# A change to a kernel

A Trainium2 kernel in Tile. Each change is traced through the code before it is run; then its result is given, and at the end why.

## The inputs

The reference program's inputs, by name, type and shape:

~~~text
x: float32 [8, 512, 32, 32]
L0_conv_gn_w: float32 [512]
L0_conv_gn_b: float32 [512]
L0_conv_qkv_w: float32 [1536, 512]
L0_conv_qkv_b: float32 [1536]
L0_conv_proj_w: float32 [512, 512]
L0_conv_proj_b: float32 [512]
L1_conv_gn_w: float32 [512]
L1_conv_gn_b: float32 [512]
L1_conv_wq: float32 [512, 512]
L1_conv_bq: float32 [512]
L1_conv_wk: float32 [512, 512]
L1_conv_bk: float32 [512]
L1_conv_wv: float32 [512, 512]
L1_conv_bv: float32 [512]
L1_conv_wp: float32 [512, 512]
L1_conv_bp: float32 [512]
~~~

## The kernel

This version passes the check below. Parts that the changes do not touch are left out, as marked.

~~~python
import math
from contextlib import ExitStack
import concourse.bass as bass
import concourse.tile as tile
from concourse import bass_isa, mybir
from concourse._compat import with_exitstack
from concourse.masks import make_identity
F32 = mybir.dt.float32
F32R = mybir.dt.float32r
BF = mybir.dt.bfloat16
F16 = mybir.dt.float16
I32 = mybir.dt.int32
# ... lines 13 to 15 left out
P = 128
B, C, HH, WW = 8, 512, 32, 32
T = HH * WW
CC = C // P
NT = T // P
NH = T // 512
# ... lines 22 to 36 left out
V_GN0W, V_GN0B, V_PB0, V_GN1W, V_GN1B, V_BQ, V_BK, V_BP, V_BV, V_QKB = range(0, 40, 4)
V_HB = V_QKB + 2 * PAIRS
V_N = V_HB + HEADS
WP0, WQ1, WK1, WV1, WP1, NQ1, NK1, NV1 = range(8)
# ... lines 41 to 50 left out
):
    nc = tc.nc
    PSUM = bass.MemoryType.PSUM
    class InOrder:
# ... lines 55 to 74 left out
        def do(self, cost, work, ready=None):
            if InOrder.planned:
                ready = pe.t + 0.25 if ready is None else ready
                self.fill(ready)
                self.t = max(self.t, ready) + cost
            work()
            return self.t
        def later(self, name, cost, work, ready=0.0, within=30.0):
            if InOrder.planned:
                self.chores.append((name, cost, work, max(ready, pe.t), pe.t + within))
            else:
                work()
# ... lines 87 to 109 left out
        def settle(self, what):
            while True:
                i = next((i for i, c in enumerate(self.chores) if c[0] == what), None)
                if i is None:
                    return
                self.begin(i)
    dve, act, pe = InOrder(nc.vector), InOrder(nc.scalar), InOrder(nc.tensor)
    def elements(n):
        return 0.21 + n * 0.957e-3
    def chore():
        dve.fill(pe.t)
    def awaits(t):
        pe.t = max(pe.t, t + 0.1)
    x_v = x.rearrange("b (cc p) h w -> b p cc (h w)", p=P)
    out_v = out.rearrange("b (cc p) h w -> b p cc (h w)", p=P)
    const = ctx.enter_context(tc.tile_pool(name="const", bufs=1))
    small = ctx.enter_context(tc.tile_pool(name="small", bufs=4))
    dram = ctx.enter_context(tc.tile_pool(name="dram", bufs=1, space=bass.MemoryType.DRAM))
    vec = const.tile([P, V_N], F32, name="vec")
# ... lines 129 to 142 left out
    with tc.tile_pool(name="band", bufs=1) as band:
# ... lines 144 to 162 left out
    def stat_tiles(n, nm):
        return (
            small.tile([P, n, NH, 6], F32, tag=f"gst{n}", name=f"gst_{nm}"),
            small.tile([P, n, 2], F32, tag=f"gmv{n}", name=f"gmv_{nm}"),
        )
    def aggregate(mv, st, i):
        dve.bn_aggr(mv[:, i, :], st[:, i, :, :].rearrange("p a s -> p (a s)"))
    def norm_steps(
        src, dst, wcol, bank, nm, ccs=range(CC), fine=False, put=None, mv=None, apply=None
    ):
        n, c0 = len(ccs), ccs[0]
        put = put or (lambda hf, cost, work: work())
        if mv is None:
            st, mv = stat_tiles(n, nm)
# ... lines 177 to 183 left out
        ps = bank(f"gps_{nm}")[:, 0:n]
        mm(ps, lhsT=gavg, rhs=mv[:, :, 0], start=True, stop=True)
# ... lines 186 to 209 left out
        for hf in range(NH):
# ... lines 211 to 220 left out
        for _ in norm_steps(src, dst, wcol, bank, nm):
# ... lines 222 to 234 left out
    with ExitStack() as fast:
        wts = fast.enter_context(tc.tile_pool(name="wts", bufs=1))
        def pair_ps(name):
            return ps_s.tile([P, 2, 512], F32, tag="s", name=name)
        def av_bank(name):
            return ps_v.tile([P, 512], F32, tag="v", name=name)
        def score_bank(name):
            return pair_ps(name)[:, 0, :]
        def bank(name):
# ... lines 244 to 248 left out
        l1p = fast.enter_context(tc.tile_pool(name="l1p", bufs=1))
        wm_d = [dram.tile([P, 2, CC // 2, C // 2], F32, tag=f"wm{n}", name=f"wm_d{n}") for n in range(4)]
        x1_d = [[[dram.tile([P, 2, 512], F32, tag=f"x1_{b}_{r}_{hf}", name=f"x1_d{b}_{r}_{hf}")
# ... lines 252 to 255 left out
        cut, at = {}, 0
# ... lines 257 to 291 left out
        with tc.tile_pool(name="p1w", bufs=1) as p1w, tc.tile_pool(
            name="p1", bufs=2
        ) as p1, tc.tile_pool(name="ps_1", bufs=8, space=PSUM) as ps_1:
# ... lines 295 to 298 left out
            col = {n: 0 for n in ("qmax", "kmax", "vmax", "qmin", "kmin", "vmin")}
# ... lines 300 to 317 left out
            def split_weights(raw, g, cs):
# ... lines 319 to 321 left out
                def second():
                    dve.tensor_tensor(low, raw, high.bitcast(F32), ALU.subtract)
                    dve.scalar_tensor_tensor(
                        mix, low.bitcast(F32), -SH, high.bitcast(F32), ALU.mult, ALU.add
                    )
# ... lines 327 to 372 left out
            def three(nm, left, right):
                a, m = (one(f"{nm}_{i}") for i in range(2))
                pairs = [(left[i][cc], right[i][cc]) for i in range(2) for cc in range(CC)]
# ... lines 376 to 437 left out
            def bias(i):
# ... lines 439 to 480 left out
            def spread0(c):
                d, mean, var, root, rstd, step, off = cols0(c)
# ... lines 483 to 509 left out
            def keep(outs, isk, hf):
# ... lines 511 to 529 left out
            second = []
# ... lines 531 to 655 left out
            for b in range(B):
                for hf in range(NH):
                    if hf == 0:
                        ahead = norm(b + 1, None if b else mv1) if b + 1 < B else iter(())
                        if b == 0:
                            side = [chores(), after(4, ahead)]
                        else:
                            side = [one_by_one(split_half(b, 1)), every_second(ahead)]
# ... lines 664 to 667 left out
                    else:
# ... lines 669 to 674 left out
                        side = [ahead]
                    n = 0
                    for _ in blocks(b, hf):
# ... lines 678 to 680 left out
                        if hf == 1 and b + 1 < B and n == (4 if b else 1):
                            for _ in ahead:
                                pass
                            side = [one_by_one(split_half(b + 1, 0))]
# ... lines 685 to 712 left out
        qkp = fast.enter_context(tc.tile_pool(name="qkp", bufs=2))
        ptp = fast.enter_context(tc.tile_pool(name="ptp", bufs=4))
        partp = fast.enter_context(tc.tile_pool(name="partp", bufs=6))
        aop = fast.enter_context(tc.tile_pool(name="aop", bufs=5))
        l2p = fast.enter_context(tc.tile_pool(name="l2p", bufs=1))
# ... lines 718 to 725 left out
        QUAD = P // 4
# ... lines 727 to 735 left out
        def inverse(sm, rows, at, scratch, nm):
            act.do(0.27, lambda: act.copy(rows, sm))
# ... lines 738 to 742 left out
            def rest():
                r = rcs[:, at : at + k]
# ... lines 745 to 751 left out
        def deal(u):
            due = [i for i, (at, *_) in enumerate(dealt) if at <= u]
            if due:
                i = next((i for i in due if dealt[i][1] not in ("fold", "wa")), due[0])
                if dealt[i][1] == "load":
                    dealt.pop(i)[2]()
                    deal(u)
                    return
                dealt.pop(i)[2]()
                if dealt[i : i + 1] and dealt[i][2].__name__ == "fetch_v":
                    dealt.pop(i)[2]()
        def settle(what):
            while True:
                i = next((i for i, (_, name, _) in enumerate(dealt) if name == what), None)
                if i is None:
                    break
                dealt.pop(i)[2]()
            dve.settle(what)
        ao = {}
        CAST_BY_DMA, CAST_BY_DVE, BY_DMA, HELD = (0, 1, 4), (6,), PAIRS * NH * NT + 10, CC + 2
        def load_pair(b, j, u=None):
            nm = f"{b}_{j}"
            raws = []
            def fetch(i, src):
                if (b, j, i) == (0, 0, 2):
                    raw = aop.tile([P, NH, 512], F32, tag="ao", name="raw_first").rearrange(
# ... lines 778 to 785 left out
            def whole(raw, _, i):
# ... lines 787 to 791 left out
            vt = qkp.tile([P, NT, P], F16, tag="v", name=f"v_{nm}")
            todo = (qt, kt, vt.rearrange("p t d -> p (t d)"))
            if b == 0:
                vfs[j] = xp.tile([P, 2, 256], F32, tag="x", name=f"vf_{nm}")[:, :, 0:P]
            def quants(i):
                for n, step in enumerate((quant, quant2, *([whole] if i == 2 and b == 0 else []))):
                    name, work = "qk" if i < 2 else "qv", lambda step=step: step(raws[i], todo[i], i)
                    if u is None or InOrder.planned:
                        dve.later(name, 0.7, work, pe.t + 12.0, 45.0)
                    else:
                        at = u + (7, 9, 15)[i] + n + (8 if b and j else 0)
                        dealt.append((at, name, work))
                        if (i, n) == (0, 1):
                            dealt.append((at, "qk", fetch_v))
# ... lines 806 to 813 left out
            if u is None or InOrder.planned:
                dve.later("qk", 0.0, fetch_v)
            return qt, kt, vt
        spare = l1p.tile([P, 7, CC // 2, 256], F32, tag="g", name="spare")
        def attention():
            units = [(b, j, hf, s) for b in range(B) for j in range(PAIRS) for hf in range(NH)
                     for s in range(NT)]
            pairs = {}
            pairs[0, 0] = load_pair(0, 0)
            pts, parts, avs, sms, rss, ready, put_off = {}, {}, {}, {}, {}, {}, {}
            st_free, at_hand = [0.0, 0.0], set()
            aside = l2p.tile([P, 3, NT // 2, 256], F32, tag="vsum", name="aside")
            def scores(u):
                b, j, hf, s = units[u]
                if hf == 0 and s == 0:
                    settle("qk")
                nm = f"{b}_{j}_{hf}"
                qt, kt, _ = pairs[b, j]
                st = pair_ps(f"st_{nm}_{s}")
                if (u < 8 or u % 4 == 1) and fold_left[0] > HELD:
                    fold_step()
                awaits(st_free[-2])
                for i, r in enumerate(HALF):
                    mm(
                        st[:, i, :], lhsT=kt[r, bass.ts(s, P)],
# ... lines 839 to 844 left out
                elif u < BY_DMA and s in CAST_BY_DMA:
                    at = (u // NT * len(CAST_BY_DMA) + CAST_BY_DMA.index(s)) % 3
                    pt = spare[:, 1 + 2 * at : 3 + 2 * at].rearrange("p i k n -> p i (k n)")
                else:
                    pt = ptp.tile([P, 2, 512], F32, tag="p", name=f"pt_{nm}_{s}")
                there = act.do(
                    1.12, lambda: act.activation(pt, st, AF.Exp, scale=esc),
                    max(pe.t + 0.25, ready.get(u - 4, 0.0) + 0.1),
                )
                st_free.append(there)
                pts[u] = pt, there
            def split(u):
                b, j, hf, s = units[u]
                pt, there = pts.pop(u)
                if not InOrder.planned:
                    for v in [v for v in put_off if v < u - 2]:
                        put_off.pop(v)()
                    deal(u)
                else:
                    for v in list(put_off):
                        at_hand.add(v)
                        dve.later("sum", elements(1024), put_off.pop(v), pe.t, 9.0)
                if plain(b, s):
                    parts[u], ready[u] = pt, there
# ... lines 869 to 871 left out
                def rest():
                    dve.tensor_tensor(two[:, 1], pt, two[:, 0], ALU.subtract)
# ... lines 874 to 878 left out
                def cast(copy=act.copy):
                    at_hand.add(u)
                    copy(two[:, 0], pt)
                    done_at = act.t if copy == act.copy else there + 1.5
                    dve.later("sum", elements(1024), rest, done_at + 0.1, 9.0)
# ... lines 884 to 889 left out
                else:
                    act.later("cast", 1.02, cast, there, 7.0)
            def need(u):
                if u in put_off:
                    put_off.pop(u)()
                while u not in ready:
                    e, name = (act, "cast") if u not in at_hand else (dve, "sum")
                    e.begin(next(i for i, c in enumerate(e.chores) if c[0] == name))
            def over_keys(us):
                need(us[-1])
                awaits(ready[us[-1]])
                pe.t += 0.12
                for u in us:
# ... lines 903 to 905 left out
                    if plain(b, s):
                        for i in range(4):
                            r = slice(i * QUAD, (i + 1) * QUAD)
# ... lines 909 to 913 left out
                    for w in range(2):
                        for i in range(4):
                            r = slice(i * QUAD, (i + 1) * QUAD)
                            mm(
                                avs[b, j, hf][r, :], lhsT=pairs[b, j][2][:, s, r],
# ... lines 919 to 921 left out
            def totals(us):
                pe.t += 0.12
                for u in us:
# ... lines 925 to 929 left out
                    for n in range(4):
                        row = sms[b, j, hf][n * QUAD : (n + 1) * QUAD, :]
                        if plain(b, s):
                            mm(row, lhsT=ones[:, 0:QUAD], rhs=parts[u - 4 + n // 2 * 4][:, n % 2, :],
                               start=False, stop=True)
                        else:
                            mm(row, lhsT=ones16, rhs=parts[u][:, n // 2, n % 2, :], start=(s == 0),
                               stop=(s == NT - 1))
                    for v in (u - 4, u) if plain(b, s) else (u,):
                        del parts[v]
            def finish(b, j, hf, u):
                nm = f"{b}_{j}"
                if hf == 0:
                    if b:
                        settle("ao")
                    ao[b, j] = aop.tile([P, NH, 512], F32, tag="ao", name=f"ao_{nm}")
                    if b == 0 and j % 2 == 1:
                        rss[b, j] = kept_u[:, 0:2].rearrange("p h k n -> p h (k n)")
                    else:
                        rss[b, j] = l1p.tile([P, NH, 512], F32, tag="rs", name=f"rs_{nm}")
                aot, rs = ao[b, j], rss[b, j]
                act.do(0.6, lambda: act.copy(aot[:, hf, :], avs.pop((b, j, hf))))
                act.do(0.6, lambda: act.copy(rs[:, hf, :], sms.pop((b, j, hf))))
                if hf == 0:
                    return
                del rss[b, j]
                n = b * PAIRS + j
                apart = small.tile([P, 2, 16], F32, tag="apart", name=f"apart_{nm}")
                for w in range(2):
                    nc.sync.dma_start(
                        apart[:, w, :],
                        rs[2 * w * QUAD : 2 * (w + 1) * QUAD : QUAD].rearrange(
                            "r h (p k) -> r h p k", k=16
                        ),
# ... lines 964 to 969 stand in the diff
                    dve.reciprocal(r, r)
                    nc.sync.dma_start(rs_d[n].rearrange("r (p k) -> (r p) k", k=16), r)
                    for i, r in enumerate(HALF):
                        nc.sync.dma_start(
                            rs[r], rs_d[n][2 * i : 2 * i + 2, :].partition_broadcast(CH)
                        )
                    if InOrder.planned:
                        dve.later("ao", elements(1100), divide, dve.t + 7.0, 20.0)
                    else:
                        dealt.append((u + (20 if j < PAIRS - 1 else 13), "ao", divide))
                if InOrder.planned:
                    dve.later("ao", 0.4, spread, pe.t + 5.0, 8.0)
                else:
                    dealt.append((u + (12 if j < PAIRS - 1 else 7), "ao", spread))
            for u in (0, 2, 4):
                for i in (u, u + 1):
# ... lines 986 to 988 left out
            for u in range(0, len(units), 4):
                b, j, hf, s = units[u]
                if hf == 0 and s == 0:
                    n = b * PAIRS + j + 1
                    if n < B * PAIRS:
                        pairs[divmod(n, PAIRS)] = load_pair(*divmod(n, PAIRS), u)
                    settle("qv")
# ... lines 996 to 1015 left out
                    over_keys((u + 2, u + 3))
                    totals((u + 2, u + 3))
                else:
                    over_keys(range(u, u + 4))
                    totals(range(u, u + 4))
                    two(split, u + 6)
                    two(scores, u + 8)
                if s == NT - 4:
                    finish(b, j, hf, u)
                two(split, u + 8)
                pe.t += 0.15
                last = (j, hf, s) == (PAIRS - 1, NH - 1, NT - 4)
                yield b + last
        xts, sums, wms, wps, mvs = {}, {}, {}, {}, {}
        def load_x2(b, dma):
            xts[b] = l1p.tile([P, CC, T], F32, tag="h", name=f"h2_{b}")
# ... lines 1032 to 1039 stand in the diff
            pieces = [(wps[0][:, cc, :], w_sq[WP0][:, cc, :]) for cc in range(CC)] + [
                (xts[0][:, cc, bass.ts(hf, 512)], x_v[0, :, cc, bass.ts(hf, 512)])
                for hf in range(NH) for cc in range(CC)
            ]
            for n, (dst, src) in enumerate(pieces):
                dealt.append((u + 3 * n, "load", lambda dst=dst, src=src: tc.add_manual_dep(
                    nc.sync.dma_start(dst, src).ins, dve.last.name, IN_ORDER, reason="order"
                )))
        def wm_tiles(b):
            two = [
                ptp1.tile([P, 4, CC // 2, C // 2], F32, tag="p1", name=f"wm_{b}_{n}")
                for n in range(2)
            ]
            wms[b] = [t[:, i : i + 2] for t in two for i in (0, 2)]
            return wms[b]
# ... lines 1055 to 1062 stand in the diff
                for oc in range(CC):
                    ps = bank(f"pj_{b}_{hf}_{oc}")
                    for cc in range(CC):
                        mm(
                            ps, lhsT=wp0[:, cc, bass.ts(oc, P)], rhs=ao[b, cc][:, hf, :],
                            start=(cc == 0), stop=(cc == CC - 1),
                        )
                    xx = xts[b][:, oc, bass.ts(hf, 512)]
                    def evict():
                        dve.scalar_tensor_tensor(
                            xx, ps, vec[:, V_PB0 + oc : V_PB0 + oc + 1], xx, ALU.add, ALU.add
                        )
                        nc.sync.dma_start(x1_d[b][oc // 2][hf][:, oc % 2, :], xx)
                    def stats(oc=oc, hf=hf, xx=xx):
                        dve.bn_stats(st[:, oc, hf, :], xx)
                        if hf == NH - 1:
                            aggregate(mvs[b], st, oc)
                    dve.do(elements(550), evict)
                    dve.later("pj", 0.62 + 0.2 * hf, stats, within=4.0)
                    chore()
                if hf + 1 < NH:
                    yield -1
            settle("pj")
            for k in [k for k in ao if k[0] == b]:
                del ao[k]
        K0, K1 = slice(0, CC // 2), slice(CC // 2, CC)
        tt = dve.tensor_tensor
        def quarters(b, hf):
            return [
                xts[b][:, k, hf * 512 + i * 256 : hf * 512 + (i + 1) * 256]
                for k in (K0, K1) for i in range(2)
            ]
        def norm1(b, bank=bank):
            def at(cc, hf):
                return xts[b][:, cc, bass.ts(hf, 512)]
            def put(hf, cost, work):
                if hf == 0:
                    dve.do(cost, work)
                else:
                    dve.later("h", cost, work, within=27.0)
            def put_sum(hf, i, work):
                if hf == 0:
                    dve.later("t4" if i == 3 else "t", elements(512), work, within=10.0 + 2.0 * i)
                else:
                    put(hf, elements(512), work)
            for n, _ in enumerate(norm_steps(
# ... lines 1109 to 1114 stand in the diff
                    for hf in range(NH):
                        h11, h12, h21, h22 = quarters(b, hf)
                        t1, t2, t4 = (sums[b][:, i, hf] for i in range(3))
                        for i, args in enumerate((
                            (t1, h12, h11), (t2, h22, t1), (h12, h22, h12), (t4, h21, t2)
                        )):
                            put_sum(hf, i, lambda args=args: tt(*args, ALU.subtract))
                yield
        def inverse1(b, hf, acc):
            nm = f"l1_{b}_{hf}"
            sm = row_sums([acc[:, bass.ts(i, P)] for i in range(4)], score_bank, nm)
            rs = l1p.tile([P, 512], F32, tag="rs1", name=f"rs1_{b}_{hf}")
            n = b * NH + hf
            rest = inverse(sm, rs[:, 0:P], NR0 + n * 4, rs1_d[n], nm)
            def spread():
                rest()
                nc.sync.dma_start(
                    rs, rs1_d[n].rearrange("(o r) n -> o (r n)", o=1).partition_broadcast(P)
# ... lines 1133 to 1141 stand in the diff
                k = left.shape[1]
# ... lines 1143 to 1149 stand in the diff
            work = (
                (0, x, True, keep, 0), (1, y, True, add, 0), (2, x, False, keep, 1),
                (3, y, True, keep, 2), (4, x, False, add, 2), (6, y, False, add, 1),
# ... lines 1153 to 1163 stand in the diff
        def a_block(b, hf, gq, u):
            h11, h3, h21, h22 = quarters(b, hf)
            t1, t2, t4 = (sums[b][:, i, hf] for i in range(3))
            a11, a12, s3, a22, s1, s2, s4 = (wa[:, i] for i in range(7))
            g11, g12, g21, g22, v1, v2, v4 = slots(gq)
            def biased(dst, ps, row):
                for t in range(2):
                    e = 2 * row + t
                    there = act.do(0.42, lambda: act.activation(
                        dst[:, t, :], ps[:, t, :], AF.Identity, bias=gb[:, e : e + 1]
                    ))
                return there
            def keep(n, ps):
                return biased(u[n], ps, min(n, 1))
            for step in seven(
                f"g_{b}_{hf}",
                ((a11, h11), (a12, h21), (s2, t2), (s3, h3), (s1, t1), (s4, h22), (a22, t4)),
                keep, lambda ps: biased(g12, ps, 0),
                lambda n, ps: dve.do(
                    elements(512), lambda: tt((g11, g21, g22)[n], ps, u[n], ALU.add)
                ),
            ):
                if hf == 0 and step == 3 and b > 0:
                    load_wm(b)
                if hf == 0 and step in (2, 5):
                    settle("t" if step == 2 else "t4")
                if step == 7:
                    for args in (
                        (v1, g11, g12, ALU.subtract), (g12, g22, g12, ALU.add),
                        (v2, g22, v1, ALU.subtract), (v4, g21, v2, ALU.subtract),
                    ):
                        if hf == 0:
                            dve.later("g", elements(512), lambda args=args: tt(*args))
                        else:
                            dve.do(elements(512), lambda: tt(*args))
                yield step
        def from_tokens(nm, b, n, rights, whole, add):
            h11, h3, h21, h22 = quarters(b, n)
            t1, t2, t4 = (sums[b][:, i, n] for i in range(3))
# ... lines 1203 to 1208 left out
            return seven(
                nm,
                ((h11, r11), (h21, r21), (t2, v2), (t1, v3), (h3, v1), (t4, r22), (h22, v4)),
                lambda n, ps: act.do(0.59, lambda: act.copy(u[n], ps)),
                whole,
                lambda n, ps: add(n, ps, u[n]),
                av_bank if spare else bank,
            )
        def v_block2(b, n, vt):
# ... lines 1218 to 1220 left out
            def part(row, col):
                m = n * NT // 2 + 2 * row
                return vt[:, m : m + 2, col * 256 : (col + 1) * 256]
            return from_tokens(
                f"v2ps_{b}_{n}", b, n, (w11, w21, w22, v1, v2, v3, v4),
                lambda ps: act.do(0.59, lambda: act.copy(part(0, 1), ps)),
                lambda i, ps, u: dve.do(
                    elements(512), lambda: tt(part(*((0, 0), (1, 0), (1, 1))[i]), ps, u, ALU.add)
                ),
            )
        def s_block(b, hf, n, gq, pts, gather):
            g11, v3, g21, g22, v1, v2, v4 = slots(gq)
            pts[n] = ptp1.tile([P, NT // 2, 512], F32, tag="p1", name=f"p2_{b}_{hf}_{n}")
            def part(row, col):
                return pts[n][:, 2 * row : 2 * row + 2, col * 256 : (col + 1) * 256]
            def exp(dst, src, ready=None):
                return act.do(
                    0.62, lambda: act.activation(dst, src, AF.Exp, scale=SM1), ready
                )
            def add(i, ps, u):
                dst = part(*((0, 0), (1, 0), (1, 1))[i])
                there = dve.do(elements(512), lambda: tt(dst, ps, u, ALU.add))
                exp(dst, dst, there + 0.1)
                if i == 1:
                    gather(pts[n], 1)
                return there
            def whole(ps):
                there = exp(part(0, 1), ps)
                gather(pts[n], 0)
                return there
            return from_tokens(
                f"s2_{b}_{hf}_{n}", b, n, (g11, g21, g22, v1, v2, v3, v4), whole, add
            )
        def o_run(b, hf, vt, vs, ps_, pts, acc, rx, between):
            a11, s3, a12, a22 = (
                vt[:, m * NT // 2 : (m + 1) * NT // 2, r * 256 : (r + 1) * 256]
                for m, r in ((0, 0), (0, 1), (1, 0), (1, 1))
            )
            s1, s2, s4 = (vs[:, i] for i in range(3))
# ... lines 1260 to 1262 left out
            t1, t2, t4 = ps_
# ... lines 1264 to 1266 left out
            at = ((0, 0), (1, 0), (1, 1))
            def add(n, ps):
                return dve.do(elements(512), lambda: tt(u[n], ps, u[n], ALU.add))
            def scale(c, col):
                w = rs[:, col * 256 : (col + 1) * 256].rearrange("p (o n) -> p o n", o=1)
                tt(*([c] + list(bass.broadcast_tensor_aps(c, w))), ALU.mult)
            def put(row, col, c):
                r = rx[row, col]
                for t in range(2):
                    e = 2 * row + t
# ... lines 1277 to 1279 left out
                c0 = hf * 512 + col * 256
                nc.sync.dma_start(out_v[b, :, 2 * row : 2 * row + 2, c0 : c0 + 256], r)
            def whole(ps):
                settle("o")
                settle("o0")
                w = rs[:, 256:512].rearrange("p (o n) -> p o n", o=1)
                there = dve.do(elements(512), lambda: tt(
                    *([u[0]] + list(bass.broadcast_tensor_aps(ps, w))), ALU.mult
                ))
                dve.later("o3", 2 * elements(256), lambda: put(0, 1, u[0]), within=8.0 + 12.0 * hf)
                return there
            def finish(n):
                row, col = at[n]
                dve.later(f"o{n}", elements(512), lambda: scale(u[n], col), rs_there, 15.0 + 30.0 * hf)
                dve.later(f"o{n}", 2 * elements(256), lambda: put(row, col, u[n]), rs_there, 15.0 + 30.0 * hf)
            final = b == B - 1
            rs_there = 0.0
            for step in seven(
                nm,
                ((a11, b11), (a12, b21), (s2, t2), (s3, t3), (s1, t1), (s4, b22), (a22, t4)),
                lambda n, ps: act.do(0.59, lambda: act.copy(u[n], ps)), whole, add,
            ):
                if step == 1:
                    settle("p2")
                    yield 1
                elif step == 3:
                    settle("p3")
                if step == 2 + (hf == NH - 1 and not final):
                    settle("acc")
                    rs = inverse1(b, hf, acc)
                    rs_there = pe.t + 9.5
                if step == 4:
                    finish(0)
                    yield from between[0]()
                elif step == 5:
                    settle("p4")
                    finish(2)
                    yield from between[1]()
                elif step == 6:
                    yield from between[2]()
                    finish(1)
                    settle("o")
                    settle("o0")
# ... lines 1323 to 1326 left out
                elif step == 7:
                    yield 1
                chore()
            if hf == 0 or final:
                settle_o()
        def settle_o():
            for n in ("o0", "o2", "o1", "o3"):
                settle(n)
        def load_x1(b, hf, row, col, rx, pool=None):
            nm = f"x1_{b}_{hf}_{row}_{col}"
            if pool is None:
                t = xp.tile([P, 2, 256], F32, tag="x", name=nm)
            else:
                t = pool.tile([P, NH, 512], F32, tag="ao", name=nm)[:, 0, :].rearrange(
                    "p (t n) -> p t n", t=2
                )
            rx[row, col] = t
            act.dma_start(t, x1_d[b][row][hf][:, :, col * 256 : (col + 1) * 256])
        def run(*blocks, at, also=None):
            for steps in zip(*blocks):
                if steps[0] == also:
                    fold_step()
                if steps[0] in (at, also):
                    yield 1
                if also is not None and steps[0] > also:
                    i = next((i for i, c in enumerate(dve.chores) if c[0] == "wm"), None)
                    if i is not None:
                        dve.begin(i)
                chore()
        def layer1(b, steps):
# ... lines 1357 to 1362 left out
            if b == 0:
                settle("t")
                fold_step()
            alike = [range(NH)] if b == B - 1 else [range(n, n + 1) for n in range(NH)]
            vs = l2p.tile([P, 3, NT // 2, 256], F32, tag="vsum", name=f"vsum_{b}")
            def a_run(hf):
                u = [(kept_u if hf else vs)[:, i, 0:2] for i in range(3)]
                gq = l1p.tile([P, 7, CC // 2, 256], F32, tag="g", name=f"g_{b}_{hf}")
                yield from run(
                    a_block(b, hf, gq, u), at=6 - hf, also=None if (b, hf) != (0, 0) else 3
                )
                return gq
            gq = yield from a_run(0)
            settle_o()
            vt = l1p.tile([P, NT, C], F32, tag="v", name=f"v2_{b}")
            if b == 0:
                settle("wm")
            for ns in alike:
                if NH - 1 in ns:
                    settle("h")
                yield from run(*(v_block2(b, n, vt) for n in ns), at=5 - ns[0])
            del wms[b]
            s1, s2, s4 = (vs[:, i] for i in range(3))
            a11, a21, a12, a22 = (
                vt[:, m * NT // 2 : (m + 1) * NT // 2, r * 256 : (r + 1) * 256]
                for m in range(2) for r in range(2)
            )
            for args in (
                (s1, a21, a22, ALU.add), (s2, s1, a11, ALU.subtract),
                (a21, a11, a21, ALU.subtract), (s4, a12, s2, ALU.subtract),
            ):
                dve.later("v", elements(1024), lambda args=args: tt(*args), within=50.0)
            settle("g")
            ahead = None
            for hf in range(NH):
                last = hf == NH - 1
                if last:
                    gq = yield from a_run(1)
                rx = {}
                for row, col in ((0, 0), (1, 1), (1, 0)):
                    load_x1(b, hf, row, col, rx)
                acc = l1p.tile([P, 512], F32, tag="acc1", name=f"acc1_{b}_{hf}")
                pts, rows = {}, []
                def gather(pt, row, acc=acc, rows=rows):
                    for i in range(2):
                        rows.append(pt[:, 2 * row + i, :])
                        if len(rows) > 1:
                            two = rows[0] if len(rows) == 2 else acc, rows[-1]
                            dve.later(
                                "acc", elements(512), lambda two=two: tt(acc, *two, ALU.add), act.t,
# ... lines 1413 to 1417 left out
                t1, t2, t4 = ps_
                for ns in alike:
                    yield from run(
                        *(s_block(b, hf, n, gq, pts, gather) for n in ns),
                        at=3 + 2 * hf - ns[0],
                    )
                    if ns[0] == 0:
                        (p11, p12) = (pts[0][:, :, c * 256 : (c + 1) * 256] for c in range(2))
                        dve.later(
                            "p", elements(1024),
                            lambda t1=t1, p11=p11, p12=p12: tt(t1, p12, p11, ALU.subtract),
                            act.t, 12.0,
                        )
                p21, p22 = (pts[1][:, :, c * 256 : (c + 1) * 256] for c in range(2))
                settle("p")
                def third(p12=p12, p22=p22):
                    settle("acc")
                    tt(p12, p22, p12, ALU.subtract)
                dve.later(
                    "p2", elements(1024), lambda t1=t1, t2=t2, p22=p22: tt(t2, p22, t1, ALU.subtract),
                    0.0, 0.5,
                )
                dve.later("p3", elements(1024), third, act.t, 9.0)
                dve.later(
                    "p4", elements(1024), lambda t4=t4, t2=t2, p21=p21: tt(t4, p21, t2, ALU.subtract),
                    act.t, 14.0,
                )
# ... lines 1445 to 1450 stand in the diff
                between = [lambda: iter((1,)), lambda: iter(()), lambda: iter(())]
                if b + 1 < B and last:
# ... lines 1453 to 1459 stand in the diff
                    def more():
                        next(ahead)
                        yield from ()
                    between = [first, more, more]
                yield from o_run(b, hf, vt, vs, ps_, pts, acc, rx, between)
            return ahead
        def fold():
            wm = wm_tiles(0)
            def wa_rows(e):
                return wa[:, e // 2 : e // 2 + 3 : 2, e % 2, :]
            def wm_rows(e):
                return wm[e // 2][:, :, e % 2, :]
            row = l1p.tile([P, C], F32, tag="acc1", name="gn1_row")
            nc.sync.dma_start(row, vbias[2:3, :].partition_broadcast(P))
            wide = spare[:, 0].rearrange("p k n -> p (k n)")[:, 0 : 2 * CC * 32].rearrange(
                "p (i e n) -> p i e n", i=2, e=CC
            )
            room = l1p.tile([P, C], F32, tag="rs1", name="fold_room")
            def through(i):
                w, _, col = ((NQ1, NK1, V_BQ), (NV1, WP1, V_BV))[i]
                z = small.tile([P, CC], F32, tag="z", name=f"z{i}")
                for e in range(CC):
                    dealt.append((0, "fold", lambda e=e: dve.tensor_tensor_reduce(
                        room, wn[w][:, e, :], row, 1.0, 0.0, ALU.mult, ALU.add,
                        accum_out=z[:, e : e + 1],
                    )))
                def last():
                    dve.tensor_add(z, z, vec[:, col : col + CC])
                    widen(wide[:, i], z)
                dealt.append((0, "fold", last))
            def room_for(name):
                return (score_bank if InOrder.planned else bank)(name)
            for i, (rows, lw, rw) in enumerate(((wa_rows, NQ1, NK1), (wm_rows, NV1, WP1))):
                for e in range(CC):
# ... lines 1494 to 1501 left out
                    act.do(0.6, lambda: act.copy(rows(e), ps.rearrange("p (a n) -> p a n", a=2)))
# ... lines 1503 to 1505 left out
                settle("fold")
                dst, w = ((gb, NK1), (ob, WP1))[i]
                by_channel, _ = weigh(
                    room_for, room, lambda e, w=w: wn[w][:, e, :], wide[:, i], f"f{i}"
# ... lines 1510 to 1512 left out
                if i == 0:
                    dve.tensor_copy(dst, tot)
                    a11, a12, a21, a22, s1, s2, s4 = (wa[:, i] for i in range(7))
                    for args in (
                        (s1, a21, a22, ALU.add), (s2, s1, a11, ALU.subtract),
                        (a21, a11, a21, ALU.subtract), (s4, a12, s2, ALU.subtract),
                    ):
                        dealt.append((0, "wa", lambda args=args: tt(*args)))
                    yield
                    load_first(24)
                else:
                    dve.tensor_add(dst, tot, vec[:, V_BP : V_BP + CC])
            (m11, m12), (m21, m22), (v1, v2), (v3, v4) = ([t[:, i] for i in range(2)] for t in wm)
            for args in (
                (v1, m11, m12, ALU.subtract), (v2, m22, v1, ALU.subtract),
                (v3, m22, m12, ALU.add), (v4, m21, v2, ALU.subtract),
            ):
                dve.later("wm", elements(1024), lambda args=args: tt(*args), within=24.0)
            def keep():
                for t, dst in zip(wm, wm_d):
                    nc.sync.dma_start(dst, t)
            dve.later("wm", 0.0, keep, within=24.0)
        def check_sums():
            bad = small.tile([P, 3], F32, tag="bad", name="bad")
            ge = raw_p.tile([P, T], F32, tag="raw", name="ge")[:, 0 : NR0 + NR1]
            for cs, lo, hi in (
                (slice(0, NR0), RS0_LO, RS0_HI), (slice(NR0, NR0 + NR1), RS_LO, RS_HI)
# ... lines 1540 to 1560 left out
        def advance():
            nonlocal done
            done = next(att, B)
        def others():
            steps = None
            for b in range(B):
                if steps is None:
                    yield from project(b)
                    steps = norm1(b)
                steps = yield from layer1(b, steps)
        folding = fold()
        fold_left = [4 * CC * 2 + 4]
        def fold_step():
            fold_left[0] -= 1
            next(folding, None)
        act.activation(const.tile([P, 1], F32, name="first_exp"), esc, AF.Exp)
        for _ in range(6):
# ... lines 1578 to 1581 left out
        for _ in range(LEAD - 1):
# ... lines 1583 to 1585 left out
        settle("wa")
# ... lines 1587 to 1592 left out
        for _, name, work in dealt:
            dve.later(name, 0.7, work, pe.t + 10.0, 24.0)
# ... lines 1595 to 1600 left out
    with tc.If(redo > 0):
        with ExitStack() as gen:
            general_phase2(
                gen, tc, x_v, out_v, w_sq, vbias, vec, q_d, k_d, v_d, scl, rcp, bhi, esc, group_norm
            )
def general_phase2(
    ctx, tc, x_v, out_v, w_sq, vbias, vec, q_d, k_d, v_d, scl, rcp, bhi, esc, group_norm
):
    nc = tc.nc
    PSUM = bass.MemoryType.PSUM
    const = ctx.enter_context(tc.tile_pool(name="gconst", bufs=1))
    small = ctx.enter_context(tc.tile_pool(name="gsmall", bufs=4))
# ... lines 1613 to 1615 left out
    t4 = ctx.enter_context(tc.tile_pool(name="t4", bufs=5))
# ... lines 1617 to 1621 left out
    def bank(name):
# ... lines 1623 to 1627 left out
    vb1 = const.tile([P, C], F32, name="vb1")
    nc.sync.dma_start(vb1, vbias[1:2, :].partition_broadcast(P))
    wres = const.tile([P, 5, CC, C], F32, name="wres")
    for i in range(5):
        nc.sync.dma_start(wres[:, i, :, :], w_sq[i])
# ... lines 1633 to 1643 left out
    def quant_qk(g):
        b, h = divmod(g, HEADS)
        j, o = divmod(h, 2)
        rows = slice(o * CH, (o + 1) * CH)
# ... lines 1648 to 1651 left out
        nc.vector.tensor_scalar(raw, raw, qk_rcp[:, 1:2], MAGIC, ALU.min, ALU.subtract)
# ... lines 1653 to 1658 left out
        ps = big_ps(f"gsm_{g}_{t}")
        for hf in range(NH):
# ... lines 1661 to 1668 left out
    def put_max(g):
        m = negm.pop(g)
# ... lines 1671 to 1676 left out
        for hf in range(NH):
            ps = bank(f"mrow_{g}_{hf}")
# ... lines 1679 to 1688 left out
    def quant_v(b):
        vq[b] = act.tile([P, NT, HEADS, CH + 1], F32, tag="v", name=f"vq_{b}")
        nc.gpsimd.memset(vq[b][:, :, :, CH : CH + 1], 1.0)
        for t in range(0, NT, 2):
            raw = rawp.tile([P, 2, C], F32, tag="raw", name=f"grv_{b}_{t}")
# ... lines 1694 to 1700 left out
    def head(g, ao):
# ... lines 1702 to 1738 left out
        for hf in range(NH):
            nc.scalar.copy(un[0 : CH + 1, bass.ts(hf, 512)], av[hf][0 : CH + 1, :])
        sums = small.tile([P, NT], F32, tag="sums", name=f"sums_{g}")
# ... lines 1742 to 1750 left out
    def project(w, src, xt, bcol, hf, nm):
        for oc in range(CC):
            ps = bank(f"{nm}_{hf}_{oc}")
            for cc in range(CC):
                nc.tensor.matmul(
                    ps,
                    lhsT=wres[:, w, cc, bass.ts(oc, P)],
                    rhs=src[:, cc, :],
                    start=(cc == 0),
                    stop=(cc == CC - 1),
                )
            xs_ = xt[:, oc, bass.ts(hf, 512)]
            nc.vector.scalar_tensor_tensor(
                xs_, ps, vec[:, bcol + oc : bcol + oc + 1], xs_, ALU.add, ALU.add
            )
    def layer1(b, xt):
# ... lines 1767 to 1772 left out
        for cc in range(CC):
# ... lines 1774 to 1793 left out
        vt = act.tile([P, NT, C], F32, tag="v", name=f"gv2_{b}")
# ... lines 1795 to 1827 left out
        for hf in range(NH):
# ... lines 1829 to 1857 left out
    for b in range(B):
# ... lines 1859 to 1861 left out
        ao = act.tile([P, CC, T], F32, tag="ah", name=f"gao_{b}")
        for h in range(HEADS):
            head(b * HEADS + h, ao)
        for hf in range(NH):
# ... lines 1866 to 1868 left out
_OUT = ((B, C, HH, WW), "float32")
def _layout(i):
# ... lines 1871 to 1876 left out
    def col(v):
# ... lines 1878 to 1895 left out
def kernel(**inputs):
# ... lines 1897 to 1903 left out
    arrays, args = {}, []
    for name in _INS:
        a = _np.ascontiguousarray(laid[name])
        arrays[f"in_{name}_dram"] = a
        args.append(nc.dram_tensor(f"in_{name}_dram", a.shape, _mybir.dt.from_np(a.dtype), kind="ExternalInput").ap())
    dt = _mybir.dt.from_np(_np.dtype(_OUT[1]))
    args.append(nc.dram_tensor("out_0_dram", _OUT[0], dt, kind="ExternalOutput").ap())
# ... lines 1911 to 1914 left out
~~~

## The check

Each version is built for the chip and then run in the instruction-level simulator with its race detector on. The run must end, and the outputs must be finite and agree with the reference within bounds. A version can fail by a data race, a semaphore race, a deadlock, NaN or inf, wrong values, a read of memory that it has not written, or a refusal by the build. The simulator fills memory that was never written with NaN and refuses most reads of bytes that still belong to an earlier tile. Tile gives a tile its slot at its first write; tiles of one tag take their slots in the order in which the code first writes them, while other ready work may be reordered; a deadlock over slots is found when the kernel is built.

## Change 1, to the kernel above

~~~diff
--- before.py
+++ after.py
@@ -964,6 +964,8 @@
                     )
                 def divide():
                     dve.scalar_tensor_tensor(aot, aot, scl[:, 2:3], rs, ALU.mult, ALU.mult)
+                    if b and j == 1:
+                        first_sums(b)
                 def spread():
                     r = rcs[:, n * 16 : (n + 1) * 16]
                     dve.tensor_add(r, apart[:, 0, :], apart[:, 1, :])
@@ -1032,8 +1034,10 @@
             for hf in range(NH):
                 dma(xts[b][:, :, bass.ts(hf, 512)], x_v[b, :, :, bass.ts(hf, 512)])
         def load_wp(b, dma):
-            wps[b] = l2p.tile([P, CC, C], F32, tag="sums", name=f"wp0_{b}")
-            dma(wps[b], w_sq[WP0])
+            wps[b] = w = l2p.tile([P, 6, CC // 2, C // 2], F32, tag="sums", name=f"wp0_{b}")
+            dma(w[:, 0:2].rearrange("p i k n -> p (i k) n"), w_sq[WP0][:, :, 0 : C // 2])
+            dma(w[:, 2], w_sq[WP0][:, CC // 2 :, C // 2 :])
+            dma(w[:, 3:6], wp_d[:, 0:3])
         def load_first(u):
             wps[0] = l2p.tile([P, CC, C], F32, tag="sums", name="wp0_0")
             xts[0] = l1p.tile([P, CC, T], F32, tag="h", name="h2_0")
@@ -1055,8 +1059,95 @@
         def load_wm(b):
             for t, src in zip(wm_tiles(b), wm_d):
                 act.dma_start(t, src)
-        def project(b, bank=bank):
+        wp_d = dram.tile([P, 4, CC // 2, C // 2], F32, tag="wp", name="wp_d")
+        def combine_wp():
+            wc = l2p.tile([P, 3, NT // 2, 256], F32, tag="vsum", name="wp_combined").rearrange(
+                "p a (s k) n -> p (a s) k n", k=2
+            )
+            a11, a12, a21, a22 = (
+                wps[0][:, k * CC // 2 : (k + 1) * CC // 2, m * 256 : (m + 1) * 256]
+                for m in range(2) for k in range(2)
+            )
+            s2, s3, s1, s4 = (wc[:, i] for i in range(4))
+            for args in (
+                (s1, a21, a22, ALU.add), (s2, s1, a11, ALU.subtract),
+                (s3, a11, a21, ALU.subtract), (s4, a12, s2, ALU.subtract),
+            ):
+                dve.later("wc", elements(512), lambda args=args: tt(*args), within=20.0)
+            dve.later("wc", 0.0, lambda: nc.sync.dma_start(wp_d, wc[:, 0:4]), within=20.0)
+        def add_bias(b):
+            for cc in range(CC):
+                act.later("xb", 1.05, lambda cc=cc: act.activation(
+                    xts[b][:, cc, :], xts[b][:, cc, :], AF.Identity,
+                    bias=vec[:, V_PB0 + cc : V_PB0 + cc + 1],
+                ), pe.t + 17.0, 24.0)
+        def first_sums(b):
+            for cc in range(CC // 2):
+                h = ao[b, cc]
+                dve.later("at", elements(512), lambda h=h: tt(
+                    h[:, :, 256:512], h[:, :, 256:512], h[:, :, 0:256], ALU.subtract
+                ), within=30.0)
+        def project_seven(b, room):
+            settle("at")
             settle("ao")
+            act.settle("xb")
+            st, mvs[b] = stat_tiles(CC, f"b{b}")
+            w = wps.pop(b)
+            a11, a12, a22, s2, s3, s1 = (w[:, i] for i in range(6))
+            t2 = room[:, 0 : NT // 2, 0:256].rearrange("p (k h) n -> p k h n", h=NH)
+            s4 = room[:, NT // 2 : NT // 2 + 2, 0:256]
+            act.dma_start(s4, wp_d[:, 3])
+            left, right = slice(0, 256), slice(256, 512)
+            def second(k):
+                tt(t2[:, k], ao[b, 2 + k][:, :, right], ao[b, k][:, :, right], ALU.subtract)
+            for k in range(2):
+                dve.do(elements(512), lambda k=k: second(k))
+            for hf in range(NH):
+                h11, t1, h21, h22 = (
+                    [ao[b, c + k][:, hf, n] for k in range(2)] for c in (0, 2) for n in (left, right)
+                )
+                th = [t2[:, k, hf] for k in range(2)]
+                q11, q12, q21, q22 = quarters(b, hf)
+                at = pair_ps(f"pj_{b}_{hf}")
+                banks = iter((at[:, 0, :], at[:, 1, :]))
+                def into(q, row, col, full, hf=hf):
+                    def add(ps):
+                        there = dve.do(elements(512), lambda: tt(q, ps, q, ALU.add))
+                        if full is not None:
+                            nc.sync.dma_start(x1_d[b][row][hf][:, :, col * 256 : (col + 1) * 256], q)
+                        return there
+                    return add
+                def stats(oc, hf=hf):
+                    dve.bn_stats(st[:, oc, hf, :], xts[b][:, oc, bass.ts(hf, 512)])
+                    if hf == NH - 1:
+                        aggregate(mvs[b], st, oc)
+                keeps = [into(q, *at_, None) for q, at_ in ((q11, (0, 0)), (q21, (1, 0)), (q22, (1, 1)))]
+                adds = [into(q, *at_, 1) for q, at_ in ((q11, (0, 0)), (q21, (1, 0)), (q22, (1, 1)))]
+                for step in seven(
+                    f"pj_{b}_{hf}",
+                    ((a11, h11), (a12, h21), (s2, th), (s3, h11), (s1, t1), (s4, h22), (a22, h21)),
+                    lambda n, ps: keeps[n](ps), into(q12, 0, 1, 1), lambda n, ps: adds[n](ps),
+                    lambda _: next(banks), True,
+                ):
+                    if step in (1, 2):
+                        for k in range(2):
+                            h = (h11, h21)[step - 1][k]
+                            args = (h, th[k], h) if step == 1 else (h, h, th[k])
+                            dve.do(elements(256), lambda args=args: tt(*args, ALU.subtract))
+                    for oc in {6: (2, 3), 7: (0, 1)}.get(step, ()):
+                        dve.later("pj", 0.62 + 0.2 * hf, lambda oc=oc: stats(oc), within=4.0)
+                    chore()
+                if hf + 1 < NH:
+                    yield -1
+            settle("pj")
+            for k in [k for k in ao if k[0] == b]:
+                del ao[k]
+        def project(b, room=None):
+            if b:
+                yield from project_seven(b, room)
+                return
+            settle("ao")
+            combine_wp()
             st, mvs[b] = stat_tiles(CC, f"b{b}")
             wp0 = wps.pop(b)
             for hf in range(NH):
@@ -1109,6 +1200,8 @@
                 at, at, V_GN1W, bank, f"b{b}", put=put, mv=mvs[b]
             )):
                 if n == 2:
+                    if b == 0:
+                        settle("wc")
                     sums[b] = l2p.tile(
                         [P, 3, NH, CC // 2, 256], F32, tag="sums", name=f"sums2_{b}"
                     )
@@ -1133,9 +1226,10 @@
                 )
             dve.later("o", 0.25, spread, pe.t + 4.0, 5.0)
             return rs
-        def seven(nm, pairs, keep, whole, add, bank=bank):
+        def seven(nm, pairs, keep, whole, add, bank=bank, alone=False):
             nonlocal turn
-            turn ^= 1
+            turn ^= not alone
+            free, side = ([0.0, 0.0], 0) if alone else (busy, turn)
             x, y = (bank(f"{nm}_{i}").rearrange("p (t n) -> p t n", t=2) for i in range(2))
             def product(n, ps, start):
                 left, right = pairs[n]
@@ -1143,7 +1237,8 @@
                 for t in range(2):
                     for i in range(k):
                         mm(
-                            ps[:, t, :], lhsT=left[:, i, bass.ts(t, P)], rhs=right[:, i, :],
+                            ps[:, t, :], lhsT=left[:, i, bass.ts(t, P)],
+                            rhs=right[i] if type(right) is list else right[:, i, :],
                             start=start and t == 0 and i == 0, stop=(i == k - 1),
                             skip_group_check=True,
                         )
@@ -1153,11 +1248,13 @@
                 (5, x, False, whole, None),
             )
             for i, (n, ps, start, out, m) in enumerate(work):
-                awaits(free[(i + turn) % 2])
+                if not alone:
+                    side = turn
+                awaits(free[(i + side) % 2])
                 product(n, ps, start)
-                free[(i + turn) % 2] = out(ps) if m is None else out(m, ps)
+                free[(i + side) % 2] = out(ps) if m is None else out(m, ps)
                 yield i + 1
-        free = [0.0, 0.0]
+        busy = [0.0, 0.0]
         turn = 0
         def slots(gq):
             return [gq[:, i] for i in (0, 3, 1, 5, 4, 2, 6)]
@@ -1445,6 +1542,7 @@
                 if last and b + 1 < B:
                     load_wp(b + 1, act.dma_start)
                     load_x2(b + 1, act.dma_start)
+                    add_bias(b + 1)
                 if done >= B:
                     load_x1(b, hf, 0, 1, rx, aop)
                 settle("v")
@@ -1453,7 +1551,7 @@
                     def first():
                         nonlocal ahead
                         yield -1
-                        yield from project(b + 1, score_bank)
+                        yield from project(b + 1, vt)
                         yield 2
                         ahead = norm1(b + 1, score_bank)
                         next(ahead)
~~~

### Trace

1. Hunks in order.
- `divide` now calls `first_sums(b)` for `b and j == 1`.
- `load_wp` fills a `[P, 6, 2, 256]` tile of tag `sums` from `w_sq[WP0]` and `wp_d`.
- New code: the DRAM tile `wp_d`, `combine_wp` (tag `vsum`), `add_bias`, `first_sums`, `project_seven` (one `pair_ps` tile per half, with `room` as scratch) and a dispatching `project`.
- `norm1` settles `wc` for b = 0.
- `seven` gains `alone` and list operands, and `free` becomes `busy`.
- `layer1` calls `add_bias(b + 1)`, and `project(b + 1, vt)` replaces the `score_bank` call.

2. Space. Tag `sums` already held `[P, 3, NH, CC // 2, 256]` = 3·2·2·256·4 = 12288 bytes. The new tile is 6·2·256·4 = 12288 bytes, so nothing grows. Tag `vsum` stays at 3·4·256·4 = 12288 bytes. `wp_combined` has six 2·256 blocks, of which four are used.

3. Weight blocks. `w[:, 0:2]` viewed as `(i k) n` receives cc 0..3, columns 0..255, so w0 is a11 (cc 0,1) and w1 is a12 (cc 2,3). w2 receives cc 2,3, columns 256..511, which is a22. In `combine_wp`, m = 0 gives a11, a12 and m = 1 gives a21, a22. It stores s2, s3, s1, s4 in order. `w[:, 3:6]` reads s2, s3, s1, and `wp_d[:, 3]` is s4. These names match the unpacking `a11, a12, a22, s2, s3, s1`.

4. Do the right-hand sums come out? `first_sums` makes the right half of ao 0 and 1 into t1 = h12 − h11. `second` then gives t2 = h22 − t1. After step 1, `(h, th[k], h)` gives h11 := t2 − h11 = h22 − h12, which is t3. After step 2, h21 := h21 − t2, which is t4. Product 0 has read h11 and product 1 has read h21 by then, and product 3 comes later. The algebra holds.

5. Accumulation. x goes P0, then P0+s2·t2, then + s1·t1, then + s4·h22. y is a12·h21, then restarts with s3·t3, then + a22·t4. `keeps[0]` and `adds[0]` give q11 + C11. `keeps[1]` and `adds[1]` give q21 + C21, index 2 gives q22 + C22, and `whole` gives q12 + C12. x and y lie in `at[:, 0, :]` and `at[:, 1, :]`, each 512 fp32, one bank each. A start on y therefore does not clear x's bits, since the Trainium skill's PSUM page limits the clear to the written bank. DVE reads one PSUM input and one SBUF input, which is legal.

6. The bias. `add_bias` queues four `xb` activations over all of `xts[b]`, and `act.settle("xb")` precedes the first eviction. They cover cc 0..3 and both halves, so each element gets the bias once. The x load precedes them in code.

7. Could `settle("at")` run before `first_sums` has queued anything? The divide of j = 1 is an `ao` chore. `finish` for j = 2, hf = 0 does `if b: settle("ao")`, so j = 1 has been divided before j = 2 opens. The `at` chores exist by then.

8. Scratch in `vt`. t2 takes `vt[:, 0:4, 0:256]`, which is `a11` of `o_run`. s4 takes `vt[:, 4:6, 0:256]`, inside its `a12`. `first` runs at step 4, after products 0 and 1 were issued. The remaining products use s1, a22 and s4 of other memory. Tile orders the overwrite behind the reads.

9. `vsum`. `aside` held the single slot, and `wp_combined` is now first written in `project(0)`, earlier than `vsum_0` was. If `aside` still had readers issued after that point, the slot wait would close a cycle. The uses of `aside`, `LEAD` and the driver are left out, so this stays a possible deadlock, not shown.

10. `seven` with `alone`: `free` is a fresh pair and `turn ^= False` leaves turn alone. For the others `side = turn` is refreshed before each item, as before. `right[i] if type(right) is list` passes `[P, 256]` APs. This closes.

11. The stats chores. Each half executes `def stats(oc, hf=hf)`, and the chore is `lambda oc=oc: stats(oc)`. The lambda fixes `oc` but looks up `stats` when it runs. The b = 0 code passes the function object, `dve.later("pj", 0.62 + 0.2 * hf, stats, within=4.0)`, which is bound. The question is whether a half-0 chore can still be pending when half 1 executes its `def`.

12. Run half 0. At step 7, `whole` does a `dve.do` that starts no earlier than pe.t + 0.25 and costs 0.21 + 0.49 = 0.70, so dve.t is beyond pe.t. Then oc 0 and 1 are queued with ready = pe.t and a deadline of pe.t + 4, and `chore()` calls `dve.fill(pe.t)`, a time DVE has already passed. The body of `fill` is left out. Its use with a time argument and a deadline says it uses gaps up to that time, and there is no gap. Then comes `yield -1`, with no `settle("pj")` before the next trip; that settle stands only after both halves.

13. A middle batch, b = 3: if the driver issues attention work at `yield -1`, PE time moves by several microseconds and the chores may drain first. The driver is unseen. The last batch, b = 7, is projected once attention for all batches has finished, because ao of batch 7 needs it; `next(att, B)` then issues nothing. Half 1 follows at once and rebinds `stats`. The pending chores for oc 0 and 1 then run with hf = 1.

14. Consequence. Those chores do `bn_stats(st[:, oc, 1, :], xts[b][:, oc, 512:1024])` and, since hf == NH − 1, `aggregate(mvs[b], st, oc)`. `st[:, 0, 0, :]` and `st[:, 1, 0, :]` are then written by nobody, while `bn_aggr` reads `st[:, i, :, :]` with both halves. `st` comes from `small`, with 4 slots under tag `gst4`. By batch 7 those bytes have belonged to earlier tiles, so the read is of data that is not this tile's. No data race is needed for it; DVE order holds throughout.

15. Remaining places. `settle("wc")` comes before the `sums2_0` write that reuses the slot of `wps[0]`. `wp_d` is written before `load_wp(1)` reads it.

16. Weighing. The arithmetic, layouts, banks and scratch hold. The late-bound `stats` leaves half-0 statistics unwritten wherever a chore outlives its half, most surely in batch 7. The earlier `vsum` claim is a weaker, unseen deadlock that would be met first at the build. The forecast is a refused read of `st` in `bn_aggr`.

Verdict before the run: it reads memory that it has not written, or goes out of bounds (chance of passing: 27 in 100).

### Result

The version read memory that it had not written, or went out of bounds.

~~~text
RuntimeError: Attempt to read data for sbuf tensor gst_b1_7698 (id: 473) accessed memory that's potentially conflicting with
  - gst_a5_2237 (line 165, id: 89)
~~~

## Trying a fix

Steps 11 to 14 found this fault. `gst_b1` is the `st` of batch 1, so the late lookup already bites there, not only in batch 7; `gst_a5` is the earlier tile whose bytes remain in the unwritten half. The chore has to bind its own half's `stats`.

~~~diff
--- before.py
+++ after.py
@@ -1136,5 +1136,7 @@
                             dve.do(elements(256), lambda args=args: tt(*args, ALU.subtract))
                     for oc in {6: (2, 3), 7: (0, 1)}.get(step, ()):
-                        dve.later("pj", 0.62 + 0.2 * hf, lambda oc=oc: stats(oc), within=4.0)
+                        dve.later(
+                            "pj", 0.62 + 0.2 * hf, lambda oc=oc, stats=stats: stats(oc), within=4.0
+                        )
                     chore()
                 if hf + 1 < NH:
~~~

Each chore now carries the `stats` of its own half, so all eight `bn_stats` slices are written, and the half-0 chores are queued before those that aggregate. No tile, byte or semaphore is added. The build already passed, which speaks against the `vsum` deadlock. What remains is a fault hidden behind batch 1: wrong values from the seven products, or the order of chores in the left-out `fill`. Both look unlikely. Chance of passing: 84 in 100.

The patched version passed the check.

The pass confirms the cause: with `stats` bound when the chore is queued, both halves of `st` are written before `bn_aggr` reads them, in the simulator; the patched version was not run on a chip. It cures the fault. It adds no wait and gives up neither overlap nor any part of the change. The order in which the left-out `fill` starts chores is borne out only by the run.

## Why change 1 failed

Python binds a lambda's default when the lambda is made, but looks up a free name when the lambda runs. That rule decides the case, and the code shows it. Before the change, the projection queued the function object `stats` itself, with `oc`, `hf` and `xx` as defaults, so a late chore kept its own half. A chip would be harmed too (not run): it would aggregate stale statistics into the group norm, without an error.

The trace in hindsight. Steps 11, 12 and 14 decided it. Steps 13, 14 and 16 rest their case on batch 7, but a chore outlived its half already at b = 1, in a slot that an earlier tile had used, and the run stopped there. Step 13 rested on the unseen driver ("may drain first"), and step 12 on the left-out body of `fill`. Step 9's possible deadlock over `vsum` is settled: the program was built and ran into batch 1, and the patched version keeps those lines and passes. That pass also supports the algebra, bias and scratch of steps 4 to 8 in the simulator.

To carry over. When a change queues deferred work from a loop that redefines a local function, check that each queued lambda binds the function as well as its index, or that the queue is drained before the next `def`.
